# A change to a kernel

A Trainium2 kernel in raw Bass. Each change is traced through the code before it is run; then its result is given, and at the end why.

## The inputs

The reference program's inputs, by name, type and shape:

~~~text
x: float32 [8, 256, 512]
ctx_2048: float32 [8, 256, 512]
L0_attn_Wq: float32 [512, 2048]
L0_attn_Wk: float32 [512, 512]
L0_attn_Wv: float32 [512, 512]
L0_attn_Wo: float32 [2048, 512]
L0_attn_bo: float32 [512]
L0_xattn_ssm_kernel: float32 [32, 512]
L0_xattn_D: float32 [32]
L0_ffn_w_gate_up: float32 [4096, 512]
L0_ffn_w_proj: float32 [512, 2048]
~~~

## The kernel

This version passes the check below. Parts that the changes do not touch are left out, as marked.

~~~python
import itertools
from contextlib import ExitStack
import concourse.bass as bass
import numpy as np
from concourse import mybir
F32 = mybir.dt.float32
# ... lines 7 to 12 stand in the diff
AX_XY = mybir.AxisListType.XY
ABSMAX = bass.bass_isa.ReduceOp.absmax
P = 128
B, S, D = 8, 256, 512
TT = S // P
DB = D // P
NH, NG, DH = 32, 8, 64
REP = NH // NG
KV = NG * DH
HALF = DH // 2
K_UNITS = KV // (2 * P)
UNITS = K_UNITS + NG
LATE = 3
EARLY = UNITS - LATE
KEY_UNITS = {0: 0, 5: 1}
QUERY_UNITS = {n: g for g, n in enumerate(n for n in range(UNITS) if n not in KEY_UNITS)}
UNIT_OF_KEYS = {j: n for n, j in KEY_UNITS.items()}
UNIT_OF_QUERIES = {g: n for n, g in QUERY_UNITS.items()}
CB = NH * DH // P
CAUSAL = S + P
HM, HD = 32, 8
ND = HD // 2
NP = HD * ND + HD // 2
WRAP = HD + ND - 1
LB = D // P
HID = 4 * D
HB = HID // P
GROUP = 64
AHEAD = 4
SHARES = B - 1
WQT = 7
GUT, FIRST_GUT = 5, 2
FIRST_PT, PT_OF_BLOCK = 4, 2
# ... lines 46 to 65 left out
def decoder_layer(nc, x, ctx_pairs, wq, wk, wv, wo, bo, kern, dcoef, w_gu, w_p, rope_cos, rope_sin, key_bias, query_bias,
                  ident, out):
    x2_d = nc.dram_tensor("x2_scratch", (B * S, D), F32).ap()
    halves_d = nc.dram_tensor("unit_halves", (UNITS, 4, HALF, REP, S), F16).ap()
    kpad_d = nc.dram_tensor("kernel_padded", (HM, P + D), F32).ap()
    guq_d = nc.dram_tensor("gate_up_ternary", (2 * HID, D), BF16).ap()
    pq_d = nc.dram_tensor("proj_ternary", (D, HID), BF16).ap()
# ... lines 73 to 81 left out
    with ExitStack() as stack:
        def sem(name):
            return stack.enter_context(nc.semaphore(name))
# ... lines 85 to 90 left out
        ln_mv = sb("ln_mv", [P, TT, 2])
# ... lines 92 to 97 left out
        with ExitStack() as p1:
# ... lines 99 to 102 left out
            xin = sb1("xin", [P, TT, D])
# ... lines 104 to 106 left out
            xres = sb1("xres", [P, TT, D])
# ... lines 108 to 115 left out
            region_o = sb1("region_o", [P, CB * D])
            v_s = sb1("v_s", [P, TT, KV])
            sum_ones = sb1("sum_ones", [P, SQ])
            region_c = sb1("region_c", [P, 3 * REP * CAUSAL + 2 * S])
            bo_s = sb1("bo_s", [P, D])
            rinv = sb1("rinv", [P, S // SQ])
            wmax = sb1("wmax", [P, SCALES])
            wmax_piece = sb1("wmax_piece", [P, O_PIECES // 2])
            wmax_row = sb1("wmax_row", [P, O_PIECES])
            wtop = sb1("wtop", [P, SCALES])
            wpow = sb1("wpow", [P, SCALES])
            winv = sb1("winv", [P, SCALES])
            wscale = sb1("wscale", [P, SCALES])
            cap_scale = sb1("cap_scale", [P, Q_PIECES])
            dist_scale = sb1("dist_scale", [P, Q_PIECES])
            undo_o = sb1("undo_o", [P, 1])
            dcol = sb1("dcol", [HM, 1])
            gthr = sb1("gthr", [P, WQT, 512 // GROUP])
            gscale = sb1("gscale", [P, WQT, 512 // GROUP], BF16)
            key_sum = sb1("key_sum", [P, 2, REP, P])
            w_bf = sb1("w_bf", [P, WQT, 512], BF16)
            wffn = sb1("wffn", [P, WQT, 512])
        with ExitStack() as p2:
            sb2 = sb_in(p2)
            x2r = sb2("x2r", [P, B * TT, D])
            hbuf = sb2("hbuf", [P, 2 * TT, D])
            ln2_var = sb2("ln2_var", [P, B * TT])
            ln2_rstd = sb2("ln2_rstd", [P, B * TT])
            kv = sb2("kv", [P, 2, LB * B, NP])
            cpair = sb2("cpair", [P, AHEAD, LB * B, WRAP])
            toep = sb2("toep", [P, AHEAD, D])
            outT = sb2("outT", [P, LB, B, HM, HD])
            with ExitStack() as p2a:
                sb2a = sb_in(p2a)
                qT = sb2a("qT", [P, LB, B, HM, WRAP])
# ... lines 151 to 158 stand in the diff
                silu = sb3("silu", [P, 2, 2 * S])
                odd_halves = sb3("odd_halves", [P, 2 * DB, S], F16)
                token_halves = sb3("token_halves", [P, TT, 2, D], F16)
                sqsum = sb3("sqsum", [P, 2, 2 * S])
                sumT = sb3("sumT", [P, S])
                mean = sb3("mean", [P, S // SQ])
                rms = sb3("rms", [P, S // SQ])
                rmsT = sb3("rmsT", [P, S])
                ones = sb3("ones", [P, P])
                square = toep[:, 0:2, :]
                pairs = cpair[:].rearrange("p a c n -> p (a c n)").bitcast(F16)
                even_hi, even_lo = [pairs[:, v * DB * S:(v + 1) * DB * S].rearrange("p (k s) -> p k s", k=DB) for v in range(2)]
                even_halves = pairs[:, 0:2 * DB * S].rearrange("p (k s) -> p k s", k=2 * DB)
                h3_halves = (even_halves, odd_halves)
                h3_hi, h3_lo = (even_hi, odd_halves[:, 0:DB]), (even_lo, odd_halves[:, DB:])
                tail_hi, tail_lo = [guT[:, k, :].bitcast(F16).rearrange("p (c s) -> p c s", c=HB) for k in range(2)]
                hn_lo = kv[:].rearrange("p a c n -> p (a c n)").bitcast(F16)[:, 0:HB * S].rearrange("p (c s) -> p c s", c=HB)
        hT_hi, hT_lo = hT_halves[:, 0:DB], hT_halves[:, DB:]
        row_halves = parts[:, RING - 1].rearrange("p a h s -> p (a h s)").bitcast(F16).rearrange("p (i v d) -> p i v d", i=TT, v=2)
        wq_raw = region_o[:].rearrange("p (k n) -> p k n", k=DB)
        wo_parts = region_o[:].bitcast(F16).rearrange("p (c v r n) -> p c v r n", v=2, c=O_PIECES, n=D)
        wo_hi = [wo_parts[:, c, 0] for c in range(O_PIECES)]
        wo_lo = [wo_parts[:, c, 1] for c in range(O_PIECES)]
        wo_slots = region_o[:].rearrange("p (c r n) -> p c r n", c=O_PIECES, n=D)
        wo_raw = ([wo_slots[:, c + O_SHIFT] for c in range(O_PIECES - O_SHIFT)]
                  + [wffn[:, 2 * c + 2:2 * c + 4, :] for c in range(O_SHIFT)])
        wk_raw = region_c[:, 0:DB * KV].rearrange("p (k n) -> p k n", k=DB)
        wv_raw = region_c[:, DB * KV:2 * DB * KV].rearrange("p (k n) -> p k n", k=DB)
        scores_end = 3 * REP * CAUSAL
        sc = region_c[:, 0:scores_end].rearrange("p (n c) -> p n c", n=3)
        rsumT = region_c[:, scores_end + S:]
        sc_first = sc[:, :, 0:REP * S].rearrange("p n (h s) -> p n h s", h=REP)
# ... lines 191 to 194 left out
        kpad = ctx_lo[0:HM, CB // 2:].rearrange("p c s -> p (c s)").bitcast(F32)[:, 0:P + D]
# ... lines 196 to 270 left out
        pv_filled = sem("pv_filled")
        sums_filled = sem("sums_filled")
        rsum_turned = sem("rsum_turned")
        rsum_inverted = sem("rsum_inverted")
        rsum_done = sem("rsum_done")
        ctx_hi_done = sem("ctx_hi_done")
        ctx_lo_done = sem("ctx_lo_done")
        pv_free = sem("pv_free")
        wo_filled = sem("wo_filled")
        wo_undone = sem("wo_undone")
        x2_ready = sem("x2_ready")
        x2_mv_done = sem("x2_mv_done")
        x2_stored = sem("x2_stored")
        w_rounded = sem("w_rounded")
        quant_step = sem("quant_step")
        spread_done = sem("spread_done")
        quant_stored = sem("quant_stored")
        x2r_in = [sem(f"x2r_in{n}") for n in range(2)]
        tern_in = sem("tern_in")
        qT_free = sem("qT_free")
        qT_last_free = sem("qT_last_free")
        h2_done = sem("h2_done")
        t2_filled = sem("t2_filled")
        qT_done = sem("qT_done")
        toep_in = [sem(f"toep_in{p}") for p in range(AHEAD)]
        kv_ready = sem("kv_ready")
        y_filled = sem("y_filled")
        y_first_filled = sem("y_first_filled")
        y_free = sem("y_free")
        halved = sem("halved")
        mix_done = sem("mix_done")
        ones_done = sem("ones_done")
        first_staged = sem("first_staged")
# ... lines 304 to 309 stand in the diff
        h3_hi_done = sem("h3_hi_done")
        h3_lo_done = sem("h3_lo_done")
        h3_in = sem("h3_in")
        up_filled = sem("up_filled")
        silu_done = sem("silu_done")
        hid_done = sem("hid_done")
        square_done = sem("square_done")
        sqsum_done = sem("sqsum_done")
        sqsum_joined = sem("sqsum_joined")
        sum_filled = sem("sum_filled")
        sum_turned = sem("sum_turned")
        rms_turned = sem("rms_turned")
        mean_done = sem("mean_done")
        rms_done = sem("rms_done")
        hn_done = sem("hn_done")
        hn_hi_done = sem("hn_hi_done")
        hn_lo_done = sem("hn_lo_done")
        down_filled = sem("down_filled")
        y_done = sem("y_done")
        out_stored = sem("out_stored")
        N_ROPE = 2
        FIRST_QUANT_STORES, QUANT_STORES = 16 * (1 + FIRST_PT), 16 * (1 + WQT - GUT)
        FIRST_LOADS, LOADS = 16 * (1 + FIRST_PT // PT_OF_BLOCK), 16 * 2
        STEPS = NG + 2
# ... lines 334 to 339 stand in the diff
        PLACED_K, PLACED_Q = 16 * 3, 16 * 2
        QUANT_STEPS = 11
        THRESHOLDS, DIGITS = 4, 8
        TURN = 512
        GU_TURNS = 2 * HID // TURN
        TURNS = GU_TURNS + HID // TURN
        SC_BANKS, PV_BANKS, SUM_BANK, WO_BANKS = (0, 1, 2), (3, 6), 7, (4, 5)
        def unit_bank(n):
            return SC_BANKS[(n + 2) % 3] if n < EARLY else WO_BANKS[(n - EARLY) % 2]
        FIRST_BANKS = (2, 0, 1, 5, 6, 3, 4, 5, 4, 5)
        AHEAD_BANKS = (4, 5, 4)
        def pv_bank(g):
            return PV_BANKS[g % 2]
        STORES = UNITS // 2
        X2_BANKS, X2_EARLY = SC_BANKS, (B - 1) * TT
        X2_LOADS = (range(0, 6), range(6, X2_EARLY))
        X2_BEHIND_OUTPUT = {3: range(0, 3), 5: range(8, 11), 6: range(11, X2_EARLY)}
        X2_BEHIND_VALUES = {6: range(3, 5), 7: range(5, 8)}
        X2_BEHIND_NORMALISE = {4: range(0, 4), 5: range(4, 7), 6: range(7, 9), 7: range(9, X2_EARLY)}
        def x2_bank(n):
            return X2_BANKS[n % 3] if n < X2_EARLY else (PV_BANKS[1], SUM_BANK)[n - X2_EARLY]
        def turned_x2(n):
            heads = slice(n % TT * (HM // TT), (n % TT + 1) * (HM // TT))
            return (bank[:, x2_bank(n), :].rearrange("p (l h r) -> p l h r", l=LB, r=HD), qT[:, :, n // TT, heads, :])
        LAST_X2 = B * TT - 1
        passed = sem("passed")
        def wait_apart(eng, signal, value):
            eng.wait_ge(signal, value)
            eng.sem_inc(passed, 1)
        block = stack.enter_context(nc.Block())
        @block.sync
        def _(sp):
            def load_x(b):
# ... lines 373 to 417 left out
            sp.dma_start(kpad[:, P:P + D], kern).then_inc(kern_in, 16)
# ... lines 419 to 470 left out
            def load_head(h, p):
                src = bass.AP(kpad_d.tensor, h * (P + D) + 1, [[1, P], [1, D]])
# ... lines 473 to 501 left out
                store_x2(b - 1)
                late_units(b)
                store_ffn(b - 1)
                next_share(b)
                next_inputs(b)
            store_x2(B - 3)
            late_units(B - 2)
            store_ffn(B - 3)
            next_share(B - 2)
            next_residual(B - 2, 4 * TT * (B - 2) + 2 * TT)
            turn_rows(B - 1)
            place_early(B - 1)
            store_x2(B - 2)
            place_units(B - 1, range(EARLY, EARLY + 1))
            next_residual(B - 1, 4 * TT * (B - 1) + 2 * TT)
            for n in range(EARLY + 1, UNITS):
                place_units(B - 1, range(n, n + 1))
            def load_x2(n):
                tiles = slice(X2_LOADS[n].start, X2_LOADS[n].stop)
                rows = x2_d[tiles.start * P:tiles.stop * P]
                sp.dma_start(x2r[:, tiles, :], rows.rearrange("(n p) d -> p n d", p=P)).then_inc(x2r_in[n], 16)
            sp.wait_ge(unit_filled, UNITS * B)
            for n in range(2):
                load_x2(n)
            for h in range(AHEAD):
                load_head(h, h)
            store_ffn(SHARES - 1)
            with sp.Fori(0, HM // AHEAD - 1) as n:
                for p in range(AHEAD):
                    sp.wait_ge(y_filled, AHEAD * n + p + 1)
                    load_head(AHEAD * n + p + AHEAD, p)
            def turn_halves(b, p):
                for i in range(TT):
# ... lines 535 to 551 stand in the diff
            for i in range(TT):
                sp.wait_ge(y_done, TT * (B - 1) + i + 1)
                sp.dma_start(out_t[B - 1, :, i, :], x2r[:, TT * (B - 1) + i, :]).then_inc(out_stored, 16)
            sp.wait_ge(out_stored, 16 * (B - 1 + TT))
        @block.tensor
        def _(pe):
            def split_product(dst, pairs, first, last):
                n = len(pairs)
                for k, ((lh, ll), (rh, rl)) in enumerate(pairs):
                    pe.matmul(dst, lh, rh, start=first and k == 0, stop=False)
                    pe.matmul(dst, lh, rl, start=False, stop=False)
                    mm = pe.matmul(dst, ll, rh, start=False, stop=last and k == n - 1)
                return mm
            def turn(b, i, to=0):
                pe.wait_ge(ln_done, TT * b + i + 1)
                for k in range(DB):
                    mm = pe.transpose(bank[:, to + i, k * P:(k + 1) * P], xin[:, i, k * P:(k + 1) * P], ident_s[:])
                mm.then_inc(t_filled, 1)
            def feature_tile(dst, col):
                return split_product(dst, [((w_hi[:, k, col:col + P], w_lo[:, k, col:col + P]), (hT_hi[:, k, :], hT_lo[:, k, :]))
                                           for k in range(DB)], True, True)
            def project(b, n, first=False, to=None, between=None):
                if n == 0 and not first and to is None:
                    pe.wait_ge(hT_in, 16 * TT * (b - 1))
                elif n == 0:
                    pe.wait_ge(hT_lo_done, TT * (b + 1))
                elif to is not None and n == 2:
                    pe.wait_ge(unit_turned, UNITS * b + 1)
                elif first and n in (6, 7):
                    pe.wait_ge(v_ready, n - 5)
                elif first and n >= 8:
                    pe.wait_ge(unit_turned, n - 1)
                elif not first and 3 <= n < EARLY:
# ... lines 585 to 684 left out
            def turn_x2(n):
# ... lines 686 to 688 left out
                for k in range(LB):
# ... lines 690 to 787 left out
            def convolve(h, n):
                pe.wait_ge(kv_ready, h + 1)
                convolve_some(n, slice(0, B), range(LB)).then_inc(y_filled, 1)
# ... lines 791 to 805 left out
            with pe.Fori(1, HM // AHEAD - 1) as q:
# ... lines 807 to 809 left out
            for n in range(AHEAD - 1):
                pe.wait_ge(y_free, HM - AHEAD + n - 1)
                convolve(HM - AHEAD + n, n)
            def turn_out_tile(i, to):
                for k in range(LB):
                    mm = pe.transpose(bank[:, to + i, k * P:(k + 1) * P], stage[:, k, i * P:(i + 1) * P], ident_s[:])
                mm.then_inc(to_filled, 1)
# ... lines 817 to 851 left out
                        for k in range(DB):
                            pe.matmul(dst, guT[:, k, col:col + P], h3_hi[p][:, k, :], start=(k == 0), stop=False)
                            mm = pe.matmul(dst, guT[:, k, col:col + P], h3_lo[p][:, k, :], start=False, stop=(k == DB - 1))
                mm.then_inc(up_filled, 1)
            def sum_squares(b, p, tail=False):
                pe.wait_ge(sqsum_joined, b + 1)
                if not tail:
                    pe.wait_ge(y_done, TT * b)
                pe.matmul(bank[:, 0 if tail else 4, 0:S], ones[:], sqsum[:, p, 0:S], start=True, stop=True).then_inc(sum_filled, 1)
            def down(b, last=False, tail=False):
                hi, lo, to = (tail_hi, tail_lo, 6) if tail else (hn_hi, hn_lo, 4)
                for c in range(HB):
                    if c == TAIL_SUM_AT and last:
                        sum_squares(b + 1, 1, tail=True)
                    if c % 4 == 0:
                        pe.wait_ge(hn_lo_done, 4 * b + c // 4 + 1)
                    for i in range(TT) if not tail or c < TAIL_BOTH else ():
                        pe.matmul(bank[:, to + i, :], hi[:, c, i * P:(i + 1) * P], pT[:, c, :], start=(c == 0), stop=False)
                        mm = pe.matmul(bank[:, to + i, :], lo[:, c, i * P:(i + 1) * P], pT[:, c, :], start=False,
                                       stop=(c == HB - 1))
                        if c == HB - 1:
                            mm.then_inc(down_filled, 1)
                for i in range(TT) if tail else ():
                    for c in range(TAIL_BOTH, HB):
                        pe.matmul(bank[:, to + i, :], hi[:, c, i * P:(i + 1) * P], pT[:, c, :], start=False, stop=False)
                        mm = pe.matmul(bank[:, to + i, :], lo[:, c, i * P:(i + 1) * P], pT[:, c, :], start=False,
                                       stop=(c == HB - 1))
                    mm.then_inc(down_filled, 1)
            def ffn(b, p, first=False, last=False, turned=True):
                for n in range(HB // 2):
                    if first and n == 0:
                        first_up()
                    else:
# ... lines 885 to 891 stand in the diff
                if not first:
                    down(b - 1, last)
            pe.wait_ge(y_free, HM - 2)
            pe.wait_ge(kv_ready, HM)
            convolve_some(AHEAD - 1, slice(0, 1), range(LB)).then_inc(y_first_filled, 1)
            pe.wait_ge(y_free, HM - 1)
            pe.wait_ge(first_staged, 1)
            turn_out_tile(0, FIRST_OUT)
            pe.wait_ge(first_mixed, 2)
            convolve_some(AHEAD - 1, slice(1, B), (3,))
            pe.wait_ge(staged, 1)
            turn_out_tile(1, FIRST_OUT)
            convolve_some(AHEAD - 1, slice(1, B), (2, 1))
            turn_h3_tile(0, 0, FIRST_TURN3)
            convolve_some(AHEAD - 1, slice(1, B), (0,)).then_inc(y_filled, 1)
            turn_h3_tile(0, 1, FIRST_TURN3)
            pe.wait_ge(tern_in, 16 * TURNS)
            ffn(0, 0, first=True, turned=False)
            pe.wait_ge(ones_done, 1)
            ffn(1, 1, turned=False)
            with pe.Fori(1, B // 2 - 1) as i:
                ffn(2 * i, 0)
                ffn(2 * i + 1, 1)
            ffn(B - 2, 0)
            ffn(B - 1, 1, last=True)
            down(B - 1, tail=True)
        @block.scalar
        def _(act):
            def high(b, i, at=0):
                act.wait_ge(t_filled, TT * b + i + 1)
                act.activation(hT_hi[:, :, i * P:(i + 1) * P], bank[:, at + i, :].rearrange("p (k s) -> p k s", k=DB),
                               ACT.Copy, scale=ACT_SCALE).then_inc(hT_hi_done, 1)
            def take_values(b, i):
# ... lines 925 to 930 left out
            def sum_wo_rows(c):
                act.wait_ge(wo_in[c], 16)
                n = WO_BY_ROWS.index(c)
# ... lines 934 to 951 left out
            def high_unit(b, n, first=False):
# ... lines 953 to 955 left out
                act.copy(halves[:, n % 2, 0], parts[:, n % RING, 0]).then_inc(unit_hi_done, 1)
            def round_share(f):
                act.wait_ge(wffn_in, LOADS * f + FIRST_LOADS)
                act.copy(w_bf[:], wffn[:]).then_inc(w_rounded, 1)
            def spread(f, what, dst, step, tiles):
                act.wait_ge(quant_step, QUANT_STEPS * f + step)
                act.copy(dst[:, tiles].rearrange("p t (n c) -> p t n c", c=GROUP),
# ... lines 963 to 997 left out
            def take_x2(n):
                act.wait_ge(t2_filled, n + 1)
                src, dst = turned_x2(n)
                act.copy(dst[:, :, :, 0:HD], src)
                act.copy(dst[:, :, :, HD:WRAP], src[:, :, :, 0:WRAP - HD]).then_inc(qT_free, 1)
# ... lines 1003 to 1074 left out
                        high_unit(1, step - 7)
                    if step == NG + 1:
                        for c in range(O_SHIFT):
                            high_wo(c)
                high_ctx(0, NG - 1, True)
                high_wo(O_SHIFT)
                for n in range(len(AHEAD_BANKS), EARLY):
                    for c in range(2 * n - 3, 2 * n - 1):
                        if c < O_PIECES:
                            high_wo(c)
                    if n == EARLY - 2:
                        for tiles in HALVES:
                            spread(0, gthr, w_cut, THRESHOLDS, tiles)
                    if n == EARLY - 1:
                        act.wait_ge(wo_lo_done, O_PIECES)
                        for tiles in HALVES:
                            spread(0, gscale, w_by, THRESHOLDS, tiles)
                    high_unit(1, n)
            first_batch()
            with act.Fori(1, B - 1) as b:
                attend(b)
            last_batch()
            act.wait_ge(quant_stored, QUANT_STORES * (SHARES - 1) + FIRST_QUANT_STORES)
            for n in range(TURNS):
                act.wait_ge(y_filled, n * (HM // TURNS) + 2)
                if n:
                    act.wait_ge(tern_in, 16 * n)
                if n < GU_TURNS:
                    rows = slice(n * TURN, (n + 1) * TURN)
                    act.dma_start_transpose(guT[:, :, rows], guq_d[rows]).then_inc(tern_in, 16)
                else:
                    cols = slice((n - GU_TURNS) * TURN, (n - GU_TURNS + 1) * TURN)
                    act.dma_start_transpose(pT[:, cols.start // P:cols.stop // P, :], pq_d[:, cols]).then_inc(tern_in, 16)
# ... lines 1108 to 1113 stand in the diff
                    act.activation(h3_hi[p][:, :, i * P:(i + 1) * P], bank[:, at + i, :].rearrange("p (k s) -> p k s", k=DB),
                                   ACT.Copy, scale=ACT_SCALE).then_inc(h3_hi_done, 1)
            def square_of(b, p, n, first):
                act.wait_ge(hid_done, HB // 2 * b + n + 1)
                if n >= 2 or not first:
                    act.wait_ge(sqsum_done, HB // 2 * b + n - 1)
                act.activation(square[:, n % 2], hid[:, p, 2 * n:2 * n + 2, :].rearrange("p a s -> p (a s)"),
                               ACT.Square).then_inc(square_done, 1)
            def high_hidden(b, p, q, hi=hn_hi):
                act.wait_ge(hn_done, 4 * b + q + 1)
# ... lines 1124 to 1131 stand in the diff
                    if first and n == FIRST_OUT_AT - 1:
                        act.wait_ge(mix_done, HM + 1)
                        stage_out(b + 1)
                    if n:
# ... lines 1136 to 1141 stand in the diff
                if not first and not last:
                    for i in range(TT):
                        act.wait_ge(h3_done, TT * (b + 1) + i + 1)
                        act.activation(token_halves[:, i, 0], hbuf[:, i, :], ACT.Copy, scale=ACT_SCALE).then_inc(h3_hi_done, 1)
            def stage_first(i):
                heads = slice(i * (HM // TT), (i + 1) * (HM // TT))
                act.copy(stage.rearrange("p l (h r) -> p l h r", r=HD)[:, :, heads, :],
                         outT[:, :, 0, heads, :]).then_inc((first_staged, staged)[i], 1)
            act.wait_ge(mix_done, HM // TT + 1)
            stage_first(0)
            act.wait_ge(first_mixed, 3)
            stage_first(1)
            high3(0, 0, FIRST_TURN3)
            act.activation(first_silu[:], ident_s[:, 0:1], ACT.Silu)
            act.wait_ge(y_free, HM)
            ffn(0, 0, first=True)
            ffn(1, 1)
            with act.Fori(1, B // 2 - 1) as i:
                ffn(2 * i, 0)
                ffn(2 * i + 1, 1)
            ffn(B - 2, 0)
            ffn(B - 1, 1, last=True)
            for q in range(4):
                high_hidden(B - 1, 1, q, tail_hi)
        @block.vector
        def _(dve):
            def statistics(src, i, n, mv):
                dve.bn_stats(ln_stats[:, i, :], src).then_inc(ln_step, 1)
                wait_apart(dve, ln_step, 2 * n + 1)
                dve.bn_aggr(mv, ln_stats[:, i, :]).then_inc(ln_step, 1)
            def standardise(dst, src, i, n, done):
                dve.wait_ge(rstd_done, n + 1)
                dve.tensor_scalar(dst, src, ln_mv[:, i, 0:1], ln_rstd[:, i:i + 1], ALU.subtract, ALU.mult).then_inc(done, 1)
            def prepare(b, at):
                dve.wait_ge(xin_in, 16 * (b + 1))
                for i in range(TT):
                    statistics(xin[:, i, :], i, at + i, ln_mv[:, i, :])
# ... lines 1179 to 1215 left out
            def output(b, i, dst=None):
# ... lines 1217 to 1219 left out
                scratch = ctx32[:].rearrange("p a h s -> p (a h s)")[:, i * D:(i + 1) * D]
                dve.scalar_tensor_tensor(scratch, bank[:, WO_BANKS[i], :], undo_o[:], bo_s[:], ALU.mult, ALU.add
                                         ).then_inc(wo_undone, 1)
                dve.wait_ge(wo_undone, TT * b + i + 1)
                dve.tensor_tensor(xres[:, i, :] if dst is None else dst, xres[:, i, :], scratch, ALU.add).then_inc(x2_ready, 1)
# ... lines 1225 to 1270 left out
            def largest_of_wo(c):
                n = WO_BY_MAX.index(c)
# ... lines 1273 to 1283 left out
            def statistics_of_x2(i, at):
                statistics(xres[:, i, :], i, at + i, x2_mv[:, i, :])
            def find_thresholds(f):
                base = QUANT_STEPS * f
                dve.wait_ge(w_rounded, f + 1)
                dve.tensor_reduce(gthr[:], w_bf[:].rearrange("p t (n c) -> p t n c", c=GROUP), AX_X, ALU.add,
# ... lines 1290 to 1300 left out
            def find_below(f):
                base = QUANT_STEPS * f + THRESHOLDS
                dve.wait_ge(quant_step, base + 1)
                dve.tensor_tensor(w_cut, w_bf[:], w_cut, ALU.add).then_inc(quant_step, 1)
# ... lines 1305 to 1308 left out
            def scale_digits(f, part):
# ... lines 1310 to 1316 left out
                else:
                    dve.tensor_tensor(w_ternary, w_bf[:], w_by, ALU.add).then_inc(quant_step, 1)
# ... lines 1319 to 1358 left out
            def standardise_x2(n):
# ... lines 1360 to 1368 left out
                dve.tensor_scalar(hbuf[:, n % (2 * TT), :], x2r[:, n, :], ln2_mv[:, n, 0:1], ln2_rstd[:, n:n + 1],
                                  ALU.subtract, ALU.mult).then_inc(h2_done, 1)
            def last_batch():
# ... lines 1372 to 1390 left out
                for i in range(TT):
                    output(b, i, x2r[:, X2_EARLY + i, :])
                for i in range(TT):
                    dve.wait_ge(x2_ready, TT * b + i + 1)
                    n = X2_EARLY + i
                    statistics(x2r[:, n, :], i, (2 * B - 1) * TT + i, ln2_mv[:, n, :])
                for n in range(X2_EARLY, B * TT):
                    standardise_x2(n)
            def first_batch():
# ... lines 1400 to 1432 left out
                dve.tensor_tensor(kpad[:, P:P + 1], kpad[:, P:P + 1], dcol[:], ALU.add).then_inc(kpad_step, 1)
# ... lines 1434 to 1495 left out
            def mix(h, p, first=False):
                dve.wait_ge(y_filled, h + 1)
                mix_behind(h, p, slice(0, LB * B))
                if not first:
                    dve.wait_ge(mix_done, h)
                mix_ahead(h, p, slice(0, LB * B)).then_inc(y_free, 1)
            def views(h, p, b):
                y = bank[:, 4 * p:4 * p + 4, :].rearrange("p l (b x) -> p (l b) x", b=B)
                q = qT[:, :, :, bass.ds(h, 1), :].rearrange("p l b a r -> p (l b) (a r)")
                return y[:, b], q[:, b], prod[:, p, b]
            def windows(v, offset, by):
                return bass.AP(v.tensor, v.offset + offset, [*v.ap[0:-1], *by])
            def mix_behind(h, p, b):
                y, q, slots = views(h, p, b)
                behind = ND * HD
                same = windows(q, 0, [[0, ND - 1], [1, HD]])
                dve.tensor_tensor(windows(slots, behind + 1, [[HD + 1, ND - 1], [1, HD]]), windows(y, HD, [[HD, ND - 1], [1, HD]]),
                                  same, ALU.mult)
                opposite = windows(y, ND * HD, [[1, ND]])
                dve.tensor_tensor(windows(slots, behind, [[HD + 1, ND]]), opposite, windows(q, ND, [[1, ND]]), ALU.mult)
                dve.tensor_tensor(windows(slots, HD * HD - ND, [[1, ND]]), opposite, windows(q, 0, [[1, ND]]), ALU.mult)
            def mix_ahead(h, p, b):
                y, q, slots = views(h, p, b)
                ahead = [[HD, ND], [1, HD]]
                return dve.tensor_tensor(windows(slots, 0, ahead), windows(y, 0, ahead), windows(q, 0, [[1, ND], [1, HD]]), ALU.mult)
            def gather(h, p, b=slice(0, LB * B), terms=ND):
                if terms == ND:
                    dve.wait_ge(halved, h + 1)
                slots = views(h, p, b)[2]
                out = outT[:, :, :, bass.ds(h, 1), :].rearrange("p l b a r -> p (l b) (a r)")[:, b]
                return dve.tensor_reduce(out, windows(slots, 0, [[1, HD], [HD, terms]]), AX_X, ALU.add)
            mix(0, 0, first=True)
            mix(1, 1, first=True)
            gather(0, 0).then_inc(mix_done, 1)
            with dve.Fori(1, HM // 2 - 1) as hp:
                for p in range(2):
                    mix(2 * hp + p, p)
                    gather(2 * hp + p - 1, 1 - p).then_inc(mix_done, 1)
            mix(HM - 2, 0)
            def residual_tile(b, i, at=OUT):
                tok = x2r[:, bass.ds(TT * b + i, 1), :].rearrange("p a d -> p (a d)")
                dve.wait_ge(to_filled, TT * b + i + 1)
                dve.tensor_tensor(tok, bank[:, at + i, :], tok, ALU.add).then_inc(x3_done, 1)
                wait_apart(dve, x3_done, TT * b + i + 1)
                statistics(tok, i, 2 * B * TT + TT * b + i, ln_mv[:, i, :])
# ... lines 1541 to 1546 stand in the diff
                    standardise(hbuf[:, i, :], tok, i, B + 3 + b, h3_done)
            def low3(b, p, at=OUT):
                for i in range(TT):
                    dve.wait_ge(h3_hi_done, TT * b + i + 1)
                    dve.scalar_tensor_tensor(h3_lo[p][:, :, i * P:(i + 1) * P], bank[:, at + i, :].rearrange("p (k s) -> p k s", k=DB),
                                             ACT_SCALE, h3_hi[p][:, :, i * P:(i + 1) * P], ALU.mult, ALU.subtract
                                             ).then_inc(h3_lo_done, 1)
            def gated(b, p, n):
                dve.wait_ge(silu_done, HB // 2 * b + n + 1)
                dve.scalar_tensor_tensor(hid[:, p, 2 * n:2 * n + 2, :].rearrange("p a s -> p (a s)"), bank[:, 2 + n % 2, :],
                                         1.0 / ACT_SCALE, silu[:, n % 2], ALU.mult, ALU.mult).then_inc(hid_done, 1)
            def mean_square(b, at=4):
                dve.wait_ge(sum_filled, b + 1)
                dve.transpose(sumT[:], bank[:, at, 0:S]).then_inc(sum_turned, 1)
                wait_apart(dve, sum_turned, b + 1)
                dve.tensor_scalar(mean[:], sumT[:].rearrange("p (n c) -> p n c", c=SQ)[:, :, 0], 1.0 / (HID * ACT_SCALE ** 2),
                                  RMS_EPS / ACT_SCALE ** 2, ALU.mult, ALU.add).then_inc(mean_done, 1)
            def spread_rms(b):
                wait_apart(dve, rms_done, b + 1)
                dve.transpose(rmsT[:], rms[:].unsqueeze(2).to_broadcast([P, S // SQ, SQ])).then_inc(rms_turned, 1)
            def scaled(b, p, q):
                if q == 0:
                    dve.wait_ge(rms_turned, b + 1)
                    dve.wait_ge(square_done, HB // 2 * (b + 1))
                h = hid[:, p, 4 * q:4 * q + 4, :]
                dve.tensor_tensor(h, h, rmsT[:].unsqueeze(1).to_broadcast([P, 4, S]), ALU.mult).then_inc(hn_done, 1)
            def low_hidden(b, p, q, hi=hn_hi, lo=hn_lo):
                dve.wait_ge(hn_hi_done, 4 * b + q + 1)
                rows = slice(4 * q, 4 * q + 4)
                dve.tensor_tensor(lo[:, rows, :], hid[:, p, rows, :], hi[:, rows, :], ALU.subtract).then_inc(hn_lo_done, 1)
            def finish(b, at=4):
                for i in range(TT):
                    tok = x2r[:, bass.ds(TT * b + i, 1), :].rearrange("p a d -> p (a d)")
                    dve.wait_ge(down_filled, TT * b + i + 1)
                    dve.scalar_tensor_tensor(tok, bank[:, at + i, :], 1.0 / ACT_SCALE, tok, ALU.mult, ALU.add).then_inc(y_done, 1)
            def ffn(b, p, first=False, last=False):
                for n in range(HB // 2):
                    if first and n == FIRST_OUT_AT + 1:
                        residual(b + 1)
                    if first and n == FIRST_OUT_AT + 2:
                        residual_standardised(b + 1)
                    if first and n == FIRST_TURN3_AT + 1:
                        low3(b + 1, 1 - p)
                    if n == 2 and not first:
                        spread_rms(b - 1)
                    if not first and 2 <= n < 6:
                        scaled(b - 1, 1 - p, n - 2)
                    gated(b, p, n)
                    if first and n == 0:
                        gather(HM - 2, 0, others)
                        gather(HM - 1, 1, others).then_inc(mix_done, 2)
                        dve.wait_ge(mix_done, HM + 1)
                        dve.memset(ones[:], 1.0).then_inc(ones_done, 1)
                    if not first and 2 <= n < 6:
                        low_hidden(b - 1, 1 - p, n - 2)
# ... lines 1602 to 1608 stand in the diff
                        dve.wait_ge(h3_hi_done, TT * (b + 1) + i + 1)
                        dve.scalar_tensor_tensor(token_halves[:, i, 1], hbuf[:, i, :], ACT_SCALE, token_halves[:, i, 0],
                                                 ALU.mult, ALU.subtract).then_inc(h3_lo_done, 1)
                if not (first or last):
                    finish(b - 1)
            one, others = slice(0, LB * B, B), slice(1, LB * B)
            gather(HM - 3, 1, one).then_inc(first_mixed, 1)
            dve.wait_ge(y_first_filled, 1)
            mix_behind(HM - 1, 1, one)
            dve.wait_ge(first_mixed, 1)
            mix_ahead(HM - 1, 1, one).then_inc(first_mixed, 1)
            dve.wait_ge(first_mixed, 2)
            gather(HM - 1, 1, one, terms=HD)
            gather(HM - 2, 0, one, terms=HD).then_inc(first_mixed, 1)
            residual_tile(0, 0, FIRST_OUT)
            residual_tile(0, 1, FIRST_OUT)
            for i in range(TT):
                standardise(hbuf[:, i, :], x2r[:, i, :], i, B + 2 + i, h3_done)
            low3(0, 0, FIRST_TURN3)
            gather(HM - 3, 1, others).then_inc(mix_done, 1)
            dve.wait_ge(y_filled, HM)
            mix_behind(HM - 1, 1, others)
            dve.wait_ge(mix_done, HM - 1)
            mix_ahead(HM - 1, 1, others).then_inc(y_free, 1)
            ffn(0, 0, first=True)
            ffn(1, 1)
            with dve.Fori(1, B // 2 - 1) as i:
                ffn(2 * i, 0)
                ffn(2 * i + 1, 1)
            ffn(B - 2, 0)
            ffn(B - 1, 1, last=True)
            mean_square(B - 1, at=0)
            spread_rms(B - 1)
# ... lines 1642 to 1648 left out
        def _(pool):
            def deviation(n, steps=None, mv=ln_mv, var=ln_var, rstd=ln_rstd, tiles=slice(0, TT)):
                wait_apart(pool, ln_step, 2 * TT * (n + 1) if steps is None else steps)
                v, r = var[:, tiles], rstd[:, tiles]
                pool.tensor_scalar(v, mv[:, tiles, 1], LN_EPS, None, ALU.add).then_inc(var_done, 1)
# ... lines 1654 to 1659 left out
            def add_parts(b, n):
                slot = parts[:, n % RING]
                pool.wait_ge(unit_turned, UNITS * b + n + 1)
                pool.tensor_tensor(slot[:, 0], slot[:, 0], slot[:, 1], ALU.add).then_inc(unit_summed, 1)
            def mask(b, g):
                wait_apart(pool, exp_done, NG * b + g + 1)
                for s in (sc_first[:, g % 3, :, 0:P], sc_second[:, g % 3]):
                    last = pool.affine_select(s, s, pattern=[[0, REP], [1, P]],
                                              compare_op=ALU.is_ge, fill=0.0, base=0, channel_multiplier=-1)
                last.then_inc(masked, 1)
            def add_keys(b, g):
# ... lines 1671 to 1674 left out
                pool.tensor_tensor(key_sum[:, g % 2], sc_first[:, g % 3, :, P:S], sc_second[:, g % 3], ALU.add).then_inc(keys_added, 1)
# ... lines 1676 to 1679 left out
            def keep_x2(b, steps):
                wait_apart(pool, ln_step, steps)
                pool.tensor_copy(ln2_mv[:, bass.ds(TT * b, TT), :], x2_mv[:]).then_inc(x2_mv_done, 1)
# ... lines 1683 to 1699 left out
            def products(n):
                p = n % 2
                c = cpair[:, n]
                ahead = bass.AP(c.tensor, c.offset, [c.ap[0], [WRAP, LB * B], [1, ND], [1, HD]])
                here = c[:, :, 0:HD].unsqueeze(2).to_broadcast([P, LB * B, ND, HD])
# ... lines 1705 to 1769 left out
            def halve(h, p):
                pool.wait_ge(y_free, h + 1)
                slots = prod[:, p]
                pool.tensor_tensor(slots[:, :, 0:ND * HD], slots[:, :, 0:ND * HD], slots[:, :, ND * HD:], ALU.add
# ... lines 1774 to 1780 left out
            with pool.Fori(1, HM // AHEAD) as q:
# ... lines 1782 to 1787 left out
            halve(HM - 2, 0)
            def accumulate(b, p, n):
# ... lines 1790 to 1792 left out
                else:
                    pool.wait_ge(sqsum_done, HB // 2 * b + n)
                    pool.tensor_tensor(sqsum[:, p], sqsum[:, p], square[:, n % 2], ALU.add).then_inc(sqsum_done, 1)
                if n == HB // 2 - 1:
                    pool.wait_ge(sqsum_done, HB // 2 * (b + 1))
                    pool.tensor_tensor(sqsum[:, p, 0:S], sqsum[:, p, 0:S], sqsum[:, p, S:], ALU.add).then_inc(sqsum_joined, 1)
# ... lines 1799 to 1801 left out
            def ffn(b, p, first=False, last=False):
                for n in range(HB // 2):
                    if n == (FIRST_OUT_AT + 1 if first else HB // 2 - 1) and not last:
# ... lines 1805 to 1810 left out
            halve(HM - 1, 1)
            pool.wait_ge(mix_done, HM + 1)
# ... lines 1813 to 1818 left out
            ffn(B - 1, 1, last=True)
# ... lines 1820 to 1835 left out
    return cos, sin, key_bias, query_bias, np.eye(P, dtype=np.float32)
def kernel(x, ctx_2048, L0_attn_Wq, L0_attn_Wk, L0_attn_Wv, L0_attn_Wo, L0_attn_bo, L0_xattn_ssm_kernel, L0_xattn_D,
# ... lines 1838 to 1840 left out
    def by_units(w):
        return np.asarray(w).reshape(D, -1, REP, HALF, 2).transpose(0, 1, 4, 3, 2).reshape(D, -1)
    def by_halves(w):
        return np.asarray(w).reshape(NG, REP, 2, SQ, D).transpose(0, 2, 1, 3, 4).reshape(NH * DH, D)
    c = np.asarray(ctx_2048).reshape(B, HM, HD, LB, P).transpose(1, 4, 3, 0, 2)[:, ::-1]
    c = np.concatenate([c, c[..., 0:WRAP - HD]], axis=-1).reshape(HM, P, LB * B, WRAP)
# ... lines 1847 to 1855 left out
    out = nc.dram_tensor("out", (B, S, D), F32, kind="ExternalOutput").ap()
# ... lines 1857 to 1859 left out
~~~

## The check

Each version is built for the chip and then run in the instruction-level simulator with its race detector on. The run must end, and the outputs must be finite and agree with the reference within bounds. A version can fail by a data race, a semaphore race, a deadlock, NaN or inf, wrong values, a read of memory that it has not written, or a refusal by the build. The simulator fills memory that was never written with NaN and refuses most reads of bytes that still belong to an earlier tile.

## Change 1, to the kernel above

~~~diff
--- before.py
+++ after.py
@@ -7,6 +7,7 @@
 F16 = mybir.dt.float16
 BF16 = mybir.dt.bfloat16
 I32 = mybir.dt.int32
+U16 = mybir.dt.uint16
 ALU = mybir.AluOpType
 ACT = mybir.ActivationFunctionType
 AX_X = mybir.AxisListType.X
@@ -151,8 +152,12 @@
                 prod = sb2a("prod", [P, 2, LB * B, HD * HD])
                 guT = sb2a("guT", [P, DB, 2 * HID], BF16)
                 pT = sb2a("pT", [P, HB, D], BF16)
+                out_planes = sb2a("out_planes", [P, TT, 2, LB, P], U16)
+                token_planes = sb2a("token_planes", [P, TT, 2, D], U16)
+                out_rows = sb2a("out_rows", [P, TT, D])
             with ExitStack() as p3:
                 sb3 = sb_in(p3)
+                outT16 = outT[:].bitcast(U16)
                 stage = hbuf[:, TT:, :].rearrange("p a d -> p (a d)").rearrange("p (l s) -> p l s", l=LB)
                 hid = sb3("hid", [P, 2, HB, S])
                 hn_hi = sb3("hn_hi", [P, HB, S], F16)
@@ -304,6 +309,9 @@
         first_mixed = sem("first_mixed")
         staged = sem("staged")
         to_filled = sem("to_filled")
+        planes_done = sem("planes_done")
+        planes_in = sem("planes_in")
+        rows_done = sem("rows_done")
         x3_done = sem("x3_done")
         h3_done = sem("h3_done")
         t3_filled = sem("t3_filled")
@@ -334,6 +342,7 @@
         WO_AFTER = 5
         WO_SEEN = 4
         OUT_AT = HB // 2 - 3
+        ROWS_AT = (3, 4)
         FIRST_OUT_AT, FIRST_TURN3_AT = 3, 6
         FIRST_OUT, FIRST_TURN3, OUT = 0, 2, 6
         TAIL_SUM_AT, TAIL_BOTH = 5, 3 * HB // 4
@@ -535,17 +544,26 @@
                     wait_apart(sp, h3_lo_done, TT * b + i + 1)
                     sp.dma_start_transpose(h3_halves[p][:, :, i * P:(i + 1) * P],
                                            token_halves[:, i].rearrange("p v d -> p (v d)")).then_inc(h3_in, 16)
+            def turn_planes(b):
+                for i in range(TT):
+                    wait_apart(sp, planes_done, TT * (b - 2) + i + 1)
+                    sp.dma_start_transpose(token_planes[:, i].rearrange("p v (l d) -> p (v l) d", d=P),
+                                           out_planes[:, i].rearrange("p v l s -> p (v l s)")).then_inc(planes_in, 16)
             def store_rows(b):
                 sp.wait_ge(y_done, TT * (b + 1))
                 sp.dma_start(out_t[b], x2r[:, bass.ds(TT * b, TT), :]).then_inc(out_stored, 16)
             sp.wait_ge(tern_in, 16 * TURNS)
+            turn_planes(2)
             turn_halves(2, 0)
             store_rows(0)
             with sp.Fori(1, B // 2 - 1) as i:
+                turn_planes(2 * i + 1)
                 turn_halves(2 * i + 1, 1)
                 store_rows(2 * i - 1)
+                turn_planes(2 * i + 2)
                 turn_halves(2 * i + 2, 0)
                 store_rows(2 * i)
+            turn_planes(B - 1)
             turn_halves(B - 1, 1)
             store_rows(B - 3)
             store_rows(B - 2)
@@ -885,7 +903,7 @@
                         up(b, p, n, not first or n >= 2, turned)
                     if n == 1 and not first:
                         sum_squares(b - 1, 1 - p)
-                    if n == (FIRST_OUT_AT if first else OUT_AT) and not last:
+                    if first and n == FIRST_OUT_AT:
                         turn_out(b + 1)
                     if first and n == FIRST_TURN3_AT:
                         turn_h3(b + 1)
@@ -1108,6 +1126,15 @@
             def stage_out(b):
                 act.copy(stage.rearrange("p l (h r) -> p l h r", r=HD),
                          outT[:, :, bass.ds(b, 1), :, :].rearrange("p l a h r -> p l (a h) r")).then_inc(staged, 1)
+            def split_out(b):
+                for i in range(TT):
+                    tokens = outT16[:, :, bass.ds(b, 1), i * (HM // TT):(i + 1) * (HM // TT)]
+                    act.copy(out_planes[:, i].rearrange("p v l s -> p l s v"),
+                             tokens.rearrange("p l a h (r v) -> p l (a h r) v", v=2)).then_inc(planes_done, 1)
+            def join_rows(b, i):
+                act.wait_ge(planes_in, 16 * TT * (b - 1))
+                act.wait_ge(x3_done, TT * (b - 1) + i + 1)
+                act.copy(out_rows[:, i].bitcast(U16).rearrange("p (d v) -> p v d", v=2), token_planes[:, i]).then_inc(rows_done, 1)
             def high3(b, p, at=OUT):
                 for i in range(TT):
                     act.wait_ge(t3_filled, TT * b + i + 1)
@@ -1124,8 +1151,7 @@
                 act.copy(hi[:, 4 * q:4 * q + 4, :], hid[:, p, 4 * q:4 * q + 4, :]).then_inc(hn_hi_done, 1)
             def ffn(b, p, first=False, last=False):
                 if not (first or last):
-                    act.wait_ge(to_filled, TT * (b + 1))
-                    stage_out(b + 1)
+                    split_out(b + 1)
                 for n in range(HB // 2):
                     act.wait_ge(up_filled, HB // 2 * b + n + 1)
                     act.activation(silu[:, n % 2], bank[:, n % 2, :], ACT.Silu, scale=1.0 / ACT_SCALE).then_inc(silu_done, 1)
@@ -1136,6 +1162,8 @@
                         square_of(b, p, n - 1, first)
                     if not first and 2 <= n < 6:
                         high_hidden(b - 1, 1 - p, n - 2)
+                    if n in ROWS_AT and not (first or last):
+                        join_rows(b + 1, ROWS_AT.index(n))
                     if first and n == FIRST_TURN3_AT:
                         high3(b + 1, 1 - p)
                 square_of(b, p, HB // 2 - 1, first)
@@ -1541,6 +1569,13 @@
             def residual(b):
                 for i in range(TT):
                     residual_tile(b, i)
+            def residual_of_rows(b):
+                for i in range(TT):
+                    tok = x2r[:, bass.ds(TT * b + i, 1), :].rearrange("p a d -> p (a d)")
+                    dve.wait_ge(rows_done, TT * (b - 2) + i + 1)
+                    dve.tensor_tensor(tok, out_rows[:, i], tok, ALU.add).then_inc(x3_done, 1)
+                    wait_apart(dve, x3_done, TT * b + i + 1)
+                    statistics(tok, i, 2 * B * TT + TT * b + i, ln_mv[:, i, :])
             def residual_standardised(b):
                 for i in range(TT):
                     tok = x2r[:, bass.ds(TT * b + i, 1), :].rearrange("p a d -> p (a d)")
@@ -1602,7 +1637,7 @@
                     if n == 1 and not first:
                         mean_square(b - 1)
                     if n == OUT_AT + 1 and not (first or last):
-                        residual(b + 1)
+                        residual_of_rows(b + 1)
                 if not first and not last:
                     residual_standardised(b + 1)
                     for i in range(TT):
~~~

### Trace

1. The diff, hunk by hunk.
- `U16` is added.
- Three tiles join `p2a` behind `pT`: `out_planes` [P,2,2,4,128] U16, `token_planes` [P,2,2,512] U16 and `out_rows` [P,2,512] F32. `outT16` is a U16 view of `outT`.
- Semaphores `planes_done`, `planes_in` and `rows_done` are added, with `ROWS_AT = (3, 4)`.
- SP gets `turn_planes(b)` for b = 2..7, each before `turn_halves(b)`.
- PE keeps `turn_out` only in the first `ffn`.
- ACT replaces the `to_filled` wait and `stage_out(b + 1)` by `split_out(b + 1)`, and adds `join_rows` at n = 3 and 4.
- DVE replaces `residual(b + 1)` by `residual_of_rows(b + 1)` at n = `OUT_AT + 1`.

2. Constants: HB = 16, so HB//2 = 8, OUT_AT = 5 and OUT_AT+1 = 6. ACT's middle calls are ffn(1)..ffn(6), which handle batches 2..7. SP calls planes 2; then 3, 4 (i=1) and 5, 6 (i=2); then 7. The sets match.

3. Shapes of `split_out`. `outT16` is [P,4,8,32,16]. With a batch and 16 heads taken, `(r v)` gives r = 8, v = 2, and `p l (a h r) v` is [P,4,128,2]. The head step is 16 and r covers 8×2 = 16, so they merge. The output view `p l s v` is [P,4,128,2]. ScalarE computes in fp32 internally, and every value of 0..65535 is exact there, so the copied halves keep their bits. Both operands are in SBUF at 2-byte multiples.

4. Does the transpose put the features in place? The source is [128,1024] with column (v, l, s); the destination is [128,8,128]. Element (s, (v l), d) takes source partition d, column (v,l,s), so `token_planes` holds token s, feature l*128+d, half v. `join_rows` writes it to U16 column 2d+v of `out_rows`, which restores the fp32 word. The form equals that of `turn_halves`, whose source is also 1024 two-byte columns. The Trainium skill lists the transpose dtype as 2-byte and names bf16 and fp16. uint16 has the width, but whether the builder takes it is not settled by the printed lines.

5. Is `outT` complete when ACT reads it in ffn(1)? ACT's ffn(0) runs `act.wait_ge(mix_done, HM + 1)` at n = 2. The +2 on `mix_done` hangs on the last gather, `gather(HM - 1, 1, others)`, behind all the other gathers on DVE. The read is ordered.

6. Counts on `planes_done`. split_out(2) gives 1 and 2; turn_planes(2) waits 1 and 2. Batch 4 waits 5 and 6; batch 7 waits 11 and 12, the final total. `planes_in`: batch 2 ends at 32 and join_rows(2) waits 32; batch 7 waits 192 = 6×32. Two DMAs share the semaphore, so a partial value would say nothing about either. The wait is for the full total, and batch b+1's DMAs cannot start before `split_out(b + 1)`, which stands after that wait. No early completion can fill the count.

7. Reuse of the buffers.
- `out_planes` is rewritten by split_out(3) in ffn(2), after join_rows(2,0) on ACT waited for both transposes that read it. Closed.
- `token_planes` is rewritten by turn_planes(3), which waits for split_out(3). That copy follows join_rows(2,1) on ACT's strict FIFO, so the old reader is ahead of it.
- `out_rows[:, 0]` is rewritten by join_rows(3,0), which waits x3_done ≥ 5. Batches 0 and 1 give 4, and the fifth increment is residual_of_rows(2) tile 0, the reader. For batch 2 the wait is 3 and 4, already reached by residual(1).

8. `rows_done`: join_rows(2) gives 1 and 2; residual_of_rows(2) waits 1 and 2; batch 7 waits 11 and 12. `x3_done` still grows by 2 a batch, with `wait_apart(dve, x3_done, TT * b + i + 1)` before the statistics. Both inputs of the DVE add start in one quadrant.

9. Can SP's order hang? turn_planes(3) stands behind turn_halves(2) and store_rows(0). The latter needs y_done = 2, from finish(0) at the end of DVE's ffn(1). ACT needs planes 3 only at n = 3 of ffn(2). Nothing in DVE's ffn(1) needs planes 3. Transposes from ACT are finished before SP's first `turn_planes` by `sp.wait_ge(tern_in, 16 * TURNS)`, so the new transposes never overlap ACT's stream. No cycle appears.

10. Removed PE work. `to_filled` now stops at 4, and its remaining printed waits are residual_tile for batches 0 and 1, ending at 4. Banks 6 and 7 lose traffic until the tail. The body of `turn_out` is left out, but it still runs for b = 1 with `stage_out(1)`. Nothing printed waits for more.

11. Does the new memory fit? The new tiles follow `pT` while all of `p2` is live. `sb_in` is left out, but tiles without a dtype carry fp32 data. Bytes per partition in `p2`:
- x2r 8·2·512·4 = 32768; hbuf 8192; ln2_var and ln2_rstd 128
- kv, with NP = 36: 2·32·36·4 = 9216
- cpair, with WRAP = 11: 4·32·11·4 = 5632
- toep 8192; outT 4·8·32·8·4 = 32768

The sum is 96896. In `p2a`: qT 4·8·32·11·4 = 45056, prod 2·32·64·4 = 16384, guT 4·4096·2 = 32768, pT 16·512·2 = 16384; sum 110592. Together they make 207488 before the change.

12. The change adds 4096 + 4096 + 4096 = 12288, giving 219776 without the outer small tiles (`ln_mv` and its neighbours, partly left out). The Trainium skill's SBUF page gives 224 KiB active on trn2, less 16 KiB of DMA-descriptor scratch, about 208 KiB = 212992 bytes. Before the change 5504 bytes were left for the outer tiles. After it the sum is 6784 bytes over. Without that reservation (limit 229376) it would fit, but no printed line removes it.

13. Could the new tiles reuse freed room? They are in `sb2a`, live together with qT, prod, guT and pT; `p3` opens only after `p2a` closes. The `p3` tiles lie under guT (about 59 KiB against the 60 KiB of qT and prod) and do not lower the peak. The peak of `p2` is at the end of `p2a`, so the overrun stands.

14. Weighing. The protocol of planes and rows closes; its riskiest access, the rewrite of `token_planes`, is held by `wait_apart(sp, planes_done, ...)`. The space sum exceeds the usable size whatever the schedule, and it is met when the kernel is built. The remaining doubt is whether the scratch is reserved in this build. The forecast is a refusal for lack of SBUF space, with a pass as the alternative.

Verdict before the run: the build refuses it (chance of passing: 35 in 100).

### Result

The version passed the check. It also gave the right result on a Trainium2 chip.

## Why change 1 passed

A near version failed with a semaphore race:

~~~text
SemaphoreRace: Activation (I-5937) waits for semaphore $213 planes_in >= 16, which can be met by SP (I-627) (incremented it to 16) and also by SP (I-630) (incremented it to 32): on hardware the wait may pass after either.
~~~

From that version to this one:

~~~diff
--- before.py
+++ after.py
@@ -1133,5 +1133,5 @@
                              tokens.rearrange("p l a h (r v) -> p l (a h r) v", v=2)).then_inc(planes_done, 1)
             def join_rows(b, i):
-                act.wait_ge(planes_in, 16 * (TT * (b - 2) + i + 1))
+                act.wait_ge(planes_in, 16 * TT * (b - 1))
                 act.wait_ge(x3_done, TT * (b - 1) + i + 1)
                 act.copy(out_rows[:, i].bitcast(U16).rearrange("p (d v) -> p v d", v=2), token_planes[:, i]).then_inc(rows_done, 1)
~~~

The place where it could most easily have broken is the read of `token_planes` in `join_rows`. `turn_planes(b)` issues two transposes, and both increment `planes_in` by 16. On SP the second does not wait for the first to land; its own wait is on `planes_done`. The Trainium skill's DMA page says completion is not FIFO per issuing engine and that only the full count shows that all data landed.

The near version waited for `16 * (TT * (b - 2) + i + 1)`, which is 16 for b = 2, i = 0. The message says SP's I-627 or I-630 can meet that, so the copy could read tile 0 while its transpose was still in flight. Now both tiles wait for `16 * TT * (b - 1)`: 32 for batch 2, 192 for batch 7, the sum of every transpose issued so far. The next batch's transposes wait on `planes_done` from `split_out(b + 1)`, which ACT issues after those waits, so they cannot fill the count.

The rule comes from the message and the skill page. Reuse is also ordered: ACT is strict FIFO, so `join_rows` precedes the next `split_out`, and `out_rows` waits for `x3_done`. No printed wait on `to_filled` goes beyond count 4. The sizes fit too, since the build accepted them.

The trace in hindsight. Steps 12 to 14 went wrong. Step 11 and the sum in step 12 recount correctly (96896 + 110592 + 12288 = 219776), but step 12 took 212992 bytes as the builder's limit. Step 13 was right that the new tiles raise the peak of `p2`, but its conclusion that "the overrun stands" rests on the same limit. The build accepted the kernel, so likely the 16 KiB was not held back in this build, and 219776 lies under the 229376 active bytes. If so, the Trainium skill's figure of about 208 KiB was not the limit of this build.

That page ties the 16 KiB to the SWDGE descriptor ring. Every DMA that is printed is issued by SP or ACT, such as `sp.dma_start_transpose` and `act.dma_start_transpose`, which are HWDGE. No printed line settles whether the reservation was made. Step 12 noticed the gap to 229376 but let it weigh too little, and step 14 still forecast a refusal although it named the reservation as the remaining doubt.

Step 6 was right: it found the shared semaphore and the full total that closes it, the very point where the near version failed. Step 4's doubt about uint16 is answered by the pass.

To carry over. When two DMAs in flight share a completion semaphore, check that each consumer waits for the total of all those issued, and that every later DMA's increment is ordered after that wait or after the increments it counts. A space sum that exceeds only the limit less the SWDGE descriptor reservation is not a certain refusal where no printed line settles whether that reservation was made.
